# A change to a kernel

A Trainium2 kernel in raw Bass. Each change is traced through the code before it is run; then its result is given, and at the end why.

## The inputs

From the reference program:

~~~python
kernel_name = 'mk_gps_d2_gnn_r16_a771d1'
~~~

The reference program's inputs, by name, type and shape:

~~~text
x: float32 [625, 1024]
src: int32 [20000]
dst: int32 [20000]
edge_type_8: int32 [20000]
L0_gnn_weight: float32 [8, 1024, 1024]
L0_gnn_root: float32 [1024, 1024]
L0_gnn_bias: float32 [1024]
L0_gnn_w_gate: float32 [2048, 1024]
L0_gnn_b_gate: float32 [1024]
L0_mix_Wq: float32 [1024, 1024]
L0_mix_bq: float32 [1024]
L0_mix_Wk: float32 [1024, 1024]
L0_mix_bk: float32 [1024]
L0_mix_Wv: float32 [1024, 1024]
L0_mix_bv: float32 [1024]
L0_mix_Wo: float32 [1024, 1024]
L0_mix_bo: float32 [1024]
L0_ffn_q_nw: float32 [255, 1024]
L0_ffn_q_nb: float32 [255]
L0_ffn_q_w1: float32 [256, 1024, 16]
L0_ffn_q_b1: float32 [256, 16]
L0_ffn_q_w2: float32 [256, 16, 1024]
L0_ffn_q_b2: float32 [256, 1024]
L0_ffn_k_nw: float32 [255, 1024]
L0_ffn_k_nb: float32 [255]
L0_ffn_k_w1: float32 [256, 1024, 16]
L0_ffn_k_b1: float32 [256, 16]
L0_ffn_k_w2: float32 [256, 16, 1024]
L0_ffn_k_b2: float32 [256, 1024]
L0_ffn_v_nw: float32 [255, 1024]
L0_ffn_v_nb: float32 [255]
L0_ffn_v_w1: float32 [256, 1024, 16]
L0_ffn_v_b1: float32 [256, 16]
L0_ffn_v_w2: float32 [256, 16, 1024]
L0_ffn_v_b2: float32 [256, 1024]
L0_ffn_f_nw: float32 [255, 1024]
L0_ffn_f_nb: float32 [255]
L0_ffn_f_w1: float32 [256, 1024, 16]
L0_ffn_f_b1: float32 [256, 16]
L0_ffn_f_w2: float32 [256, 16, 1024]
L0_ffn_f_b2: float32 [256, 1024]
L1_gnn_W: float32 [1024, 1024]
L1_gnn_b: float32 [1024]
L1_mix_Wq: float32 [1024, 1024]
L1_mix_bq: float32 [1024]
L1_mix_Wk: float32 [1024, 1024]
L1_mix_bk: float32 [1024]
L1_mix_Wv: float32 [1024, 1024]
L1_mix_bv: float32 [1024]
L1_mix_Wo: float32 [1024, 1024]
L1_mix_bo: float32 [1024]
L1_ffn_index_b: int32 [128]
L1_ffn_index_t: int32 [128]
L1_ffn_sw1: float32 [512, 1024]
L1_ffn_sb1: float32 [512]
L1_ffn_sw2: float32 [512, 1024]
L1_ffn_sb2: float32 [512]
L1_ffn_sw3: float32 [1024, 512]
L1_ffn_sb3: float32 [1024]
L1_ffn_s_ln_g: float32 [512]
L1_ffn_s_ln_b: float32 [512]
L1_ffn_sg_w: float32 [1, 1024]
L1_ffn_sg_b: float32 [1]
L1_ffn_eg_w: float32 [8, 1024]
L1_ffn_eg_b: float32 [8]
L1_ffn_exp_bias: float32 [8]
L1_ffn_ew1: float32 [8, 512, 1024]
L1_ffn_eb1: float32 [8, 512]
L1_ffn_ew2: float32 [8, 512, 1024]
L1_ffn_eb2: float32 [8, 512]
L1_ffn_ew3: float32 [8, 1024, 512]
L1_ffn_eb3: float32 [8, 1024]
L1_ffn_sel_ln_g: float32 [512]
L1_ffn_sel_ln_b: float32 [512]
~~~

## The kernel

This version passes the check below. Parts that the changes do not touch are left out, as marked.

~~~python
from contextlib import ExitStack
import numpy as np
import concourse.bass as bass
from concourse import mybir
F32 = mybir.dt.float32
BF16 = mybir.dt.bfloat16
F32R = mybir.dt.float32r
I32 = mybir.dt.int32
U32 = mybir.dt.uint32
U16 = mybir.dt.uint16
F16 = mybir.dt.float16
ALU = mybir.AluOpType
ACT = mybir.ActivationFunctionType
AX_X = mybir.AxisListType.X
N = 625
T = 125
NT = N // T
HC = 313
NC2 = 2 * HC
D = 1024
P = 128
KC = D // P
R = 8
E = 20000
E_P = 125
BUCKETS = R * NT
PACK = 2 * P
HEAD = 64
LEAVES = 256
LEAF_W = 16
# ... lines 31 to 35 left out
RUNS = {"q": [(0, 9), (9, STEPS)], "k": [(0, STEPS)], "v": [(0, STEPS)], "f": [(0, STEPS)]}
# ... lines 37 to 41 left out
RING = 8
PAIRS = 4
PACKS = (E + BUCKETS * (PACK - 1)) // PACK
PACKS += PACKS % 2
HEADS = 16
# ... lines 47 to 51 left out
COLS = {}
_at = 0
for _name, _n in [("gnn0_b", 8), ("gate_b", 8), ("mix0_bq", 8), ("mix0_bo", 8),
                  ("q_nb", 2), ("k_nb", 2), ("v_nb", 2), ("f_nb", 2),
                  ("q_b1", GROUPS), ("k_b1", GROUPS), ("v_b1", GROUPS), ("f_b1", GROUPS),
                  ("row_leaf", GROUPS), ("rights", 2),
                  ("gnn1_b", 8), ("mix1_bq", 8), ("mix1_bo", 8),
                  ("sb1", 4), ("sb2", 4), ("sb3", 8), ("ln_g", 4), ("ln_b", 4)]:
# ... lines 60 to 68 left out
    return [(f"order_{f}", 1), (f"sorted_{f}", 1), (f"plan_{f}", 1)]
# ... lines 70 to 83 stand in the diff
    at = BESIDE.index((name, m))
    return range(at * PACKS // len(BESIDE), (at + 1) * PACKS // len(BESIDE))
AT, SLOT, JOB = {}, [], {}
def _job(name, i, slot):
    AT[name, i] = len(SLOT)
# ... lines 89 to 95 stand in the diff
                  + [("nodes_q0", 1), ("nodes_q1", 1), ("nodes_k0", 1), ("leaves_q", 2), ("nodes_k1", 1)]
# ... lines 97 to 104 left out
                  + [(f"ln2_in{_t}", 1) for _t in range(NT)] + [("x_turn", NT), ("agg_l1", 8), ("rowsum", 1)]
                  + [("ln2_back", NT), ("gcn", 8)] + mix_jobs(1)
# ... lines 107 to 113 stand in the diff
            _job(_name, _i, BESIDE.index((_name, _i)) % 2)
            _next = 1 + BESIDE.index((_name, _i)) % 2
# ... lines 116 to 118 left out
        if (_name, _i) in (("gate_x", 1), ("rel0", 1)):
# ... lines 120 to 128 left out
    for part, (first, last) in enumerate(RUNS[f]):
# ... lines 130 to 142 left out
class Count:
# ... lines 144 to 147 left out
    def next(self, by=1):
        self.n += by
        return self.now()
# ... lines 151 to 158 left out
    def leave(self, turns_left, per):
# ... lines 160 to 166 stand in the diff
    ctx = ExitStack()
    with ctx:
# ... lines 169 to 172 left out
        def rounded_view(name, of, n, skip=0):
            return nc.alloc_sbuf_tensor_at(name, [P, n], F32R, offset=at_byte[of] + 4 * skip)
        def sem(name):
            return ctx.enter_context(nc.semaphore(name))
        x_dram, res_dram, xn_dram = (nc.dram_tensor(n, (P, KC, NC2), F32).ap()
# ... lines 178 to 180 left out
        big = sb("big", [P, 7, 5120])
        ring = [sb(f"ring{i}", [P, 1024]) for i in range(RING)]
        asum_wide = sb("asum", [P, NT * NC2 + 2])
        asum = asum_wide[:, 0:NT * NC2].rearrange("p (t n) -> p t n", t=NT)
        tmp_a = sb("tmp_a", [P, 1024])
        tmp_b = sb("tmp_b", [P, 1024])
        mu = sb("mu", [P, NC2])
        rstd = sb("rstd", [P, NC2])
        ident = sb("ident", [P, P])
        ones = sb("ones", [P, P])
# ... lines 191 to 195 left out
        iota_n = sb("iota_n", [P, NC2])
        shifted = sb("shifted", [P, 2 * 2 * KC])
# ... lines 198 to 203 left out
        X, XN, B2, B3, B4, B5, B6 = (feat(i) for i in range(7))
        RES, NORMED = (X, XN), (XN, X)
        assert E == E_P * chunks
        packs = PACKS
        slots = 2 * packs
        area = big[:, 4:7, :].rearrange("p a n -> p (a n)")
# ... lines 210 to 216 stand in the diff
        place_i = area[0:E_P, 13120:13120 + chunks].bitcast(I32)
        edge_i = area[0:E_P, 13280:13280 + 3 * chunks].bitcast(I32).rearrange("p (a c) -> p a c", a=3)
# ... lines 219 to 221 left out
        before_b, in_part, in_all, packs_b, ends_b, first_b, packs_bi = (
            area[0:E_P, 14720 + BUCKETS * i:14720 + BUCKETS * (i + 1)] for i in range(7))
# ... lines 224 to 229 stand in the diff
        dst_hot = [asum_flat[:, 736 + NC2 * u:736 + NC2 * (u + 1)].bitcast(BF16).rearrange(
            "p (c n) -> p c n", c=2) for u in range(2)]
        pack_out = [asum_flat[0:T, 1990 + HC * u:1990 + HC * (u + 1)].bitcast(BF16) for u in range(2)]
        iota_h = asum_flat[:, 2616:2616 + HC].bitcast(F16)
# ... lines 234 to 240 left out
        def blocks_of(part):
# ... lines 242 to 257 stand in the diff
                return dense_slot[(5, m) if m < 5 else (2, m - 5)]
# ... lines 259 to 262 left out
        mean_parts = parts_view("mean", 0, 1)
# ... lines 264 to 297 left out
        def halves(ap):
            return ap.rearrange("p (h c) -> p h c", h=2)
# ... lines 300 to 303 left out
        product_ready = sem("product_ready")
        psum_free = [sem(f"psum_free{i}") for i in range(PAIRS)]
# ... lines 306 to 308 left out
        from_scalar = sem("from_scalar")
# ... lines 310 to 314 left out
        xn_rows_spilled = sem("xn_rows_spilled")
# ... lines 316 to 325 left out
        blank_ready = sem("blank_ready")
# ... lines 327 to 345 stand in the diff
        counts_back = sem("counts_back")
# ... lines 347 to 370 left out
        rows_free = sem("rows_free")
        rows_in = sem("rows_in")
        front_rows_in = sem("front_rows_in")
# ... lines 374 to 386 left out
        shared = sb("hid_plan_heads", [P, 1024])
# ... lines 388 to 394 stand in the diff
        leaf_i = sb("leaf_i", [P, 4, NT], I32)
# ... lines 396 to 446 left out
        ln_scale = [turns_ln[0:T, 28 + u:29 + u] for u in range(2)]
# ... lines 448 to 457 stand in the diff
# ... lines 458 to 478 left out
        moe_loads = [(eb_flat, eb12), (sel_gb, sel_rows), (eb3_sb, eb3)]
        def await_taken(eng, n):
            for s in range(PAIRS):
                if uses(n, s):
                    eng.wait_ge(psum_free[s], uses(n, s))
        def await_one(eng, n):
            eng.wait_ge(psum_free[SLOT[n]], uses(n, SLOT[n]) + 1)
# ... lines 486 to 545 left out
        def _(pool):
# ... lines 547 to 558 left out
            pool.dma_start(xn_rows_dram, rows_of_slot(2)).then_inc(xn_rows_spilled, 16)
            pool.wait_ge(places_ready, 1)
            for c in range(chunks):
                pool.indirect_dma_start(
# ... lines 563 to 585 stand in the diff
# ... lines 586 to 624 left out
            def heads_rest(hp):
                pool.wait_ge(heads_high, hp + 1)
                pool.tensor_tensor(blocks_of(heads_parts[1])[:, hp, :], B2[:, hp, :],
                                   blocks_of(heads_parts[0])[:, hp, :].bitcast(F32),
                                   ALU.subtract).then_inc(heads_low, 1)
# ... lines 630 to 694 left out
            await_taken(pool, JOB["turn_q"] + NT)
            rows_back_in("v", order_i[:, 3, :])
            await_taken(pool, JOB["scores"] + NT)
            pool.dma_start(tab, tree_tab).then_inc(tables_in, 16)
            pool.wait_ge(operands_ready, stage("found_f"))
            gather_b2("f")
            await_one(pool, output_job("f", 12))
            pool.dma_start(B3, x_dram).then_inc(x_back, 16)
# ... lines 703 to 717 stand in the diff
            pool.wait_ge(product_ready, AT["o1", KC - 1] + 1)
            for dst, src in pick_loads:
# ... lines 720 to 726 stand in the diff
        def _(pe):
# ... lines 728 to 730 left out
            def mm(o, lhsT, rhs, start, stop, inc=None):
                ins = pe.matmul(o, lhsT, rhs, start=start, stop=stop)
                if inc is not None:
                    ins.then_inc(inc, 1)
                elif held[0]:
                    ins.then_inc(pieces_used, held[0])
                    held[0] = 0
                return ins
            def begin(n=None):
                n = job.n if n is None else n
                if uses(n, SLOT[n]):
                    pe.wait_ge(psum_free[SLOT[n]], job.before(n))
                return ps[SLOT[n]]
            def taken_all():
                await_taken(pe, job.n)
# ... lines 746 to 750 left out
            def feature_major(lhs_rhs, between=()):
# ... lines 752 to 759 stand in the diff
                           product_ready if (k, h) == (last, 1) else None)
                job.next()
# ... lines 762 to 768 stand in the diff
                        ins = pe.matmul(acc[0:T, 512 * h:512 * h + HC], src_hot[n % 3][:, c, :],
                                        dst_hot[n % 2][:, c, HC * h:HC * (h + 1)], start=c == 0,
                                        stop=c == 1)
                ins.then_inc(product_ready, 1)
                job.next()
# ... lines 774 to 777 left out
            def split_rows(high, parts, wait, of_input=None, between=()):
# ... lines 779 to 781 left out
# ... lines 782 to 789 stand in the diff
# ... lines 790 to 804 left out
            def dense_rows(name, m, parts, of_input=None, between=()):
                split_rows(high_of(name, m), parts, lambda: weights_parted(name, m), of_input, between)
# ... lines 807 to 834 left out
            def weight_block(act, n_out=8, name=None):
                for m in range(n_out):
                    weight_rows(act, packs_beside(name, m))
# ... lines 838 to 891 left out
            def mix(layer):
                keys, values = k_tok[layer], v_tok[layer]
# ... lines 894 to 939 stand in the diff
# ... lines 940 to 1192 left out
            acc = begin()
# ... lines 1194 to 1200 stand in the diff
                   product_ready if h else None)
# ... lines 1202 to 1253 left out
        def _(act):
            told = Count()
            def out_taken(j):
                await_one(act, j)
            def out_ready_at(j):
                act.wait_ge(product_ready, j + 1)
                return ps[SLOT[j]]
# ... lines 1261 to 1280 left out
            def narrow(x):
                return halves(x[:, 0:NC2])
            def mix_tokens(layer):
# ... lines 1284 to 1293 left out
                for t in range(NT):
# ... lines 1295 to 1303 stand in the diff
                else:
                    for m in range(3):
# ... lines 1306 to 1350 stand in the diff
                at = dense_first + KC * DENSE.index(name) + m
                act.wait_ge(piece_in[at % RING], 16 * (at // RING + 1))
                if name == "gcn" and m >= 2:
                    act.wait_ge(product_ready, AT["gcn", m - 2] + 1)
# ... lines 1355 to 1361 left out
            def take_packs(name, m):
                for n in packs_beside(name, m):
                    j = AT["pack", n]
                    p = out_ready_at(j)
                    if n >= 2:
                        act.wait_ge(pack_added, n - 1)
                    act.activation(halves(pack_out[n % 2]), halves(p[0:T, :])[:, :, 0:HC],
                                   ACT.Copy).then_inc(psum_free[SLOT[j]], 1)
# ... lines 1370 to 1420 left out
            def take_block(name, m, dst, bias):
                j = AT[name, m]
                act.activation(halves(dst[:, m, :]), halves(out_ready_at(j)[:])[:, :, 0:HC], ACT.Identity,
                               bias=col[:, COLS[bias] + m:COLS[bias] + m + 1]).then_inc(psum_free[SLOT[j]], 1)
            await_taken(act, JOB["ln0_back4"] + 1)
            act.dma_start(xn_dram, XN).then_inc(xn_spilled, 16)
# ... lines 1427 to 1454 stand in the diff
                if m >= 2:
# ... lines 1456 to 1459 left out
                act.activation(high_slot[m % 2], ring[m][:], ACT.Copy).then_inc(high_ready, 1)
# ... lines 1461 to 1471 left out
            for r in range(R):
                for m in range(2):
                    weights_high(r, m)
                for m in range(KC):
                    p = out_ready_at(AT[f"agg{r}", m])
                    act.activation(halves(mean_high[:, m, :]), halves(p[:])[:, :, 0:HC],
                                   ACT.Copy).then_inc(sums_high, 1)
                if r == 0:
                    act.wait_ge(counts_stored, 16)
                    act.wait_ge(counts_added, 1)
                    for t in range(NT):
                        act.activation(x_high[:, t, :], tok(3)[:, t, :], ACT.Copy).then_inc(x_high_ready, 1)
                if r + 1 < R:
# ... lines 1485 to 1490 stand in the diff
                    weights_high(r, m)
                if r == 0:
                    act.wait_ge(heavy_x_in, 16)
                    act.activation(x_heavy_round, x_heavy, ACT.Copy).then_inc(heavy_x_ready, 1)
# ... lines 1495 to 1591 left out
        def _(v):
            job = Count()
            heard = Count()
            def product(rows=P):
                v.wait_ge(product_ready, job.now() + 1)
                p = pair(job.n, rows)
                job.next()
                return p
# ... lines 1600 to 1604 left out
            def freed():
                return psum_free[SLOT[job.n - 1]]
            def scalar_done():
                v.wait_ge(from_scalar, heard.next())
            def bias(name, k=0):
                return col[:, COLS[name] + k:COLS[name] + k + 1]
# ... lines 1611 to 1677 left out
            def turned_rest(j, t, had):
# ... lines 1679 to 1681 left out
# ... lines 1682 to 1688 stand in the diff
                v.drain()
                v.scalar_tensor_tensor(bias_rows[layer], bias_raw[layer], ident[0:2, 1:2],
                                       bias_high[layer].bitcast(F32), ALU.mult, ALU.subtract
                                       ).then_inc(bias_ready, 1)
# ... lines 1693 to 1696 left out
            def front_rest(name, m):
                v.wait_ge(front_high, FRONT_ORDER.index((name, m)) + 1)
                v.tensor_tensor(low_slot[m], ring[m][:], high_of(name, m).bitcast(F32),
                                ALU.subtract).then_inc(front_low, 1)
            def xn_rest(k):
                v.wait_ge(front_x_high, k + 1)
                v.tensor_tensor(mean_low[:, k, :], XN[:, k, :], mean_high[:, k, :].bitcast(F32),
                                ALU.subtract).then_inc(front_x_low, 1)
# ... lines 1705 to 1749 left out
            def mix_keys(layer):
# ... lines 1751 to 1764 left out
                else:
# ... lines 1766 to 1779 stand in the diff
                assert job.n == JOB[f"q{layer}_{m}"]
# ... lines 1781 to 1812 stand in the diff
# ... lines 1813 to 2023 left out
# ... lines 2024 to 2051 stand in the diff
                    return
                if n >= 2:
                    v.wait_ge(product_ready, AT["pack", n - 2] + 1)
                else:
# ... lines 2056 to 2061 stand in the diff
                for n in packs_beside(name, m):
                    b = v.value_load(pack_bucket[:, n:n + 1], min_val=0, max_val=BUCKETS - 1)
                    acc = counts[:, bass.ds(b * NC2, NC2)]
# ... lines 2065 to 2096 stand in the diff
            def add_counts(r):
                ins = v.tensor_tensor(all_counts, all_counts, counts[:, r * NT * NC2:(r + 1) * NT * NC2], ALU.add)
                if r == 1:
                    ins.then_inc(counts_added, 1)
# ... lines 2101 to 2320 left out
            await_taken(v, JOB["x_turn"] + NT)
            for m in range(KC):
                v.scalar_tensor_tensor(halves(rstd[:]), halves(mu[:]), bias("gnn1_b", m),
                                       product(), ALU.mult, ALU.add).then_inc(freed(), 1)
                v.drain()
# ... lines 2326 to 2331 stand in the diff
# ... lines 2332 to 2465 left out
def by_output(w):
    k, n = w.shape
    return w.reshape(k // P, P, n // P, P).transpose(2, 1, 0, 3).reshape(n // P, P, k)
# ... lines 2469 to 2475 left out
    first = by_output(w1.transpose(1, 0, 2).reshape(D, LEAVES * LEAF_W))
# ... lines 2477 to 2499 left out
def kernel(**a):
    import ml_dtypes
    import concourse.bacc as bacc
# ... lines 2503 to 2509 stand in the diff
        nw = a[f"L0_ffn_{f}_nw"]
        pieces.append(by_output(np.concatenate([nw, np.zeros((1, D), nw.dtype)], 0).T))
    tree_w = np.concatenate([tree_pieces(a[f"L0_ffn_{f}_w1"], a[f"L0_ffn_{f}_w2"]) for f in "qkvf"], 0)
# ... lines 2513 to 2524 left out
    wts = np.concatenate(pieces, 0)
# ... lines 2526 to 2538 left out
    cols = np.concatenate([tables[n] for n in COLS], 1)
    xT = np.concatenate([a["x"].T, np.zeros((D, NC2 - N), a["x"].dtype)], 1)
    xT = xT.reshape(KC, P, NC2).transpose(1, 0, 2)
    n_edges = a["src"].shape[0]
    chunks = n_edges // E_P
    edges = np.stack([a[n].reshape(E_P, chunks) for n in ("src", "dst", "edge_type_8")], 1)
    mix_rows = np.stack([np.concatenate([a[f"L{i}_mix_bk"], a[f"L{i}_mix_bv"]]) for i in range(2)])
    mix_rows = np.stack([mix_rows, mix_rows], 1)
    gate = np.concatenate([a["L1_ffn_sg_w"], a["L1_ffn_eg_w"]], 0)
    gate_cols = gate.T.reshape(KC, P, 9).transpose(1, 0, 2).reshape(P, 9 * KC)
    gate_rows = np.broadcast_to(np.concatenate(
        [a["L1_ffn_sg_b"], a["L1_ffn_eg_b"], a["L1_ffn_exp_bias"]]), (P, 17))
    eb12 = np.concatenate([a["L1_ffn_eb1"], a["L1_ffn_eb2"]], 1).reshape(1, -1)
# ... lines 2552 to 2554 left out
    tree = tree_matrix().reshape(2, P, LEAVES).transpose(1, 0, 2).astype(ml_dtypes.bfloat16)
    b2 = {f"b2_{f}": a[f"L0_ffn_{f}_b2"] for f in "qkvf"}
# ... lines 2557 to 2563 stand in the diff
    arrays = {k: np.ascontiguousarray(v) for k, v in arrays.items()}
# ... lines 2565 to 2569 left out
    first = 8 + 8 * R + 16 + 32 + 6
# ... lines 2571 to 2575 left out
~~~

## The check

Each version is built for the chip and then run in the instruction-level simulator with its race detector on. The run must end, and the outputs must be finite and agree with the reference within bounds. A version can fail by a data race, a semaphore race, a deadlock, NaN or inf, wrong values, a read of memory that it has not written, or a refusal by the build. The simulator fills memory that was never written with NaN and refuses most reads of bytes that still belong to an earlier tile.

## Change 1, to the kernel above

~~~diff
--- before.py
+++ after.py
@@ -70,14 +70,17 @@
 def step_jobs(f, part):
     first, last = RUNS[f][part]
     return [(f"steps_{f}{part}", 2 * (last - first))]
+ROOTS = 5
 def mix_jobs(layer):
-    jobs = [(f"k{layer}", 5), (f"v{layer}", 5), (f"ksum{layer}", 1), (f"kv{layer}", 8), (f"kcol{layer}", 1)]
-    for m in range(KC + 2):
+    jobs = [(f"k{layer}", 5), (f"v{layer}", 5), (f"kv{layer}", 8), (f"kcol{layer}", 1)]
+    for m in range(KC + 1):
         jobs += [(f"q{layer}_{m}", 1)] if m < KC else []
-        jobs += [(f"norm{layer}_{m - 1}", 1)] if 1 <= m <= KC else []
-        jobs += [(f"apply{layer}_{m - 2}", 2)] if m >= 2 else []
+        jobs += [("root", 0)] if (layer, m) == (0, KC) else []
+        jobs += [(f"norm{layer}_{m - 1}", 1), (f"apply{layer}_{m - 1}", 1)] if m else []
+    jobs += [("root", m) for m in range(1, ROOTS)] if layer == 0 else []
     return jobs + [(f"o{layer}", 8)]
-BESIDE = [("o0", m) for m in range(8)] + [("root", m) for m in range(8)]
+BESIDE = [("o0", m) for m in range(8)] + [("root", m) for m in range(ROOTS, 8)]
+SHARE = 4
 def packs_beside(name, m):
     if (name, m) not in BESIDE:
         return range(0)
@@ -89,7 +92,7 @@
     JOB.setdefault(name, len(SLOT))
     SLOT.append(slot)
 _next = 0
-for _name, _n in ([(f"ln0_back{_t}", 1) for _t in range(NT)] + [("gate_x", 8)] + mix_jobs(0) + [("root", 8)]
+for _name, _n in ([(f"ln0_back{_t}", 1) for _t in range(NT)] + [("gate_x", 8)] + mix_jobs(0) + [("root", m) for m in range(ROOTS, 8)]
                   + [(f"{k}{r}", n) for r in range(R) for k, n in (("cnt", 1), ("agg", 8), ("rel", 8))]
                   + [("gate", 8)]
                   + norm_jobs("ln1")
@@ -107,7 +110,7 @@
                   + norm_jobs("ln3") + [("shared", 8), ("sh_sums", 1), ("gather", 1), ("sh_squares", 1),
                      ("moe_sel", 1), ("so", 8), ("onehotT", 1), ("eb3", 1), ("hit", 1), ("coef", 1),
                      ("exp", 4 * EXPERTS), ("scat", 8)]):
-    for _i in range(_n):
+    for _i in [_n] if _name == "root" else range(_n):
         if packs_beside(_name, _i):
             for _p in packs_beside(_name, _i):
                 _job("pack", _p, 2 + _p % 2)
@@ -160,7 +163,7 @@
         self.turn = 0
         self.rounds = 0
         self.n += turns_left * per
-def gps_kernel(nc, x_tok, xT, wts, tree_w, tree_b2, tree_tab, edges, cols, mix_rows, head_rows, tree, ident_rows, gate_cols, gate_rows, eb12, eb3,
+def gps_kernel(nc, x_tok, xT, wts, tree_w, tree_b2, tree_tab, edges, cols, mix_rows, tree, ident_rows, gate_cols, gate_rows, eb12, eb3,
                sel_rows, idx_rows, idx_cols, out, chunks, n_pieces):
     piece_total = sum(n_pieces.values()) + 4 * 2 * STEPS
     dense_first = n_pieces["first"] + n_pieces["nodes_f"] + 4 * 2 * STEPS
@@ -210,7 +213,6 @@
         counts = area[0:T, 0:BUCKETS * HC].bitcast(U16)
         hot_flat = area[0:E_P, 0:BUCKETS * chunks]
         run_flat = area[0:E_P, 6400:6400 + BUCKETS * chunks]
-        passed_packs = area[0:1, 2048:2048 + packs * BUCKETS].rearrange("p (k b) -> p k b", k=packs)
         in_bucket = hot_flat.rearrange("p (b c) -> p b c", b=BUCKETS)
         place = run_flat.rearrange("p (b c) -> p b c", b=BUCKETS)
         records = area[0:E_P, 12800:12800 + 2 * chunks].rearrange("p (c a) -> p c a", a=2)
@@ -224,6 +226,7 @@
         pack_f = area[0:1, 15000:15000 + packs]
         pack_bucket = area[0:1, 15120:15120 + packs].bitcast(I32)
         asum_flat = asum_wide[:, 0:NT * NC2]
+        passed_packs = asum_flat[0:1, 0:packs // 2 * BUCKETS].rearrange("p (k b) -> p k b", b=BUCKETS)
         sorted_rec = asum_flat[:, 0:2 * slots].rearrange("p (c a) -> p c a", a=2)
         src_hot = [asum_flat[:, at:at + T].bitcast(BF16).rearrange("p (c j) -> p c j", c=2)
                    for at in (480, 480 + T, 2930)]
@@ -242,16 +245,18 @@
             return part[:, 0:KC * NC2].rearrange("p (k n) -> p k n", k=KC)
         high_slot = [rounded_view(f"high_{t}", t, 1024)[:] for t in ("tmp_a", "tmp_b")]
         dense_slot = {(b, i): rounded_view(f"dense_{b}_{i}", "big", 1024, 5120 * b + 1024 * i)[:]
-                      for b in (2, 3, 5) for i in range(5)}
+                      for b in (2, 5) for i in range(5)}
         front_slot = [rounded_view(f"front_{i}", "big", 1024, 5120 * 4 + at)[:] for i, at in enumerate(
-            [6400 + 1024 * i for i in range(6)] + [13280, 0, 1024, 2048])]
+            [6400 + 1024 * i for i in range(6)] + [13280, 1024, 2048])]
         def high_of(name, m):
             if name == "k0":
-                return front_slot[m if m < 6 else (6, 7)[m - 6]]
+                return front_slot[m] if m < 7 else dense_slot[2, 4]
             if name == "v0":
-                return front_slot[8 + m if m < 2 else m - 2]
+                return front_slot[7 + m if m < 2 else m - 2]
             if name == "q0":
-                return high_slot[1] if m == 0 else dense_slot[3, m % 5]
+                return high_slot[0] if m == 0 else dense_slot[2, (m - 1) % 5]
+            if name == "root" and m < ROOTS:
+                return dense_slot[2, 2 + m % 3]
             if name in ("gcn", "root"):
                 return high_slot[m % 2]
             if name == "k1":
@@ -327,19 +332,19 @@
         blank_stored = sem("blank_stored")
         in_part_ready = sem("in_part_ready")
         places_ready = sem("places_ready")
+        buckets_ready = sem("buckets_ready")
         records_stored = sem("records_stored")
         records_in = sem("records_in")
         onehots_ready = sem("onehots_ready")
         pack_added = sem("pack_added")
         gate_spilled = sem("gate_spilled")
-        res_spilled = sem("res_spilled")
+        mix_stored = [sem(f"mix_stored{i}") for i in range(2)]
         xn_spilled = sem("xn_spilled")
         heads_in = sem("heads_in")
         rel_ready = sem("rel_ready")
         sums_high = sem("sums_high")
         counts_done = sem("counts_done")
         high_ready = sem("high_ready")
-        heads_normed = sem("heads_normed")
         sources_ready = sem("sources_ready")
         counts_stored = sem("counts_stored")
         counts_added = sem("counts_added")
@@ -388,7 +393,6 @@
         hid = shared[:, 0:4 * T].rearrange("p (a t) -> p a t", a=4)
         plan = shared[0:1, 512:512 + 8 * STEPS].bitcast(I32).rearrange("p (f a s) -> p f a s", f=4, a=2)
         order_i = shared[:, 808:828].bitcast(I32).rearrange("p (f t) -> p f t", f=4)
-        head_of = shared[0:HEADS, :]
         x_heavy = shared[0:HEAVY, :]
         x_heavy_round = rounded_view("x_heavy_round", "hid_plan_heads", D)[0:HEAVY, :]
         rank_i = sb("rank_i", [P, 4, NT], I32)
@@ -448,10 +452,11 @@
         ln_var = [turns_ln[0:T, 30 + u:31 + u] for u in range(2)]
         stats = small[:, 80:86]
         aggr = small[:, 86:88]
-        head_sums = [big[:, 6, 3040:4080], asum_wide[:, 0:1040]]
-        bd = [s[:, 0:KC * P].rearrange("p (h c) -> p h c", h=KC) for s in head_sums]
-        key_sum = [s[:, KC * P:].rearrange("p (h c) -> p h c", h=KC) for s in head_sums]
-        head_norm = [mu[0:2, :], rstd[0:2, :]]
+        head_sums = [big[:, 6, 3040:4064], asum_wide[:, 0:1024]]
+        bd = [s.rearrange("p (h c) -> p h c", h=KC) for s in head_sums]
+        key_sum = tmp_b[:, 0:KC * P].rearrange("p (h c) -> p h c", h=KC)
+        head_norm = [mu, rstd]
+        HEADS_OF = (B3, B2)
         k_tok, v_tok = (tok(2), tok(3)), (tok(3), tok(4))
         probs = big[0:T, 4, 0:NT * NC2].rearrange("p (t n) -> p t n", t=NT)
         probsT = big[0:T, 2, 0:NT * NC2].rearrange("p (t n) -> p t n", t=NT)
@@ -563,23 +568,23 @@
                     rec_dram, bass.IndirectOffsetOnAxis(ap=place_i[:, c:c + 1].bitcast(U32), axis=0),
                     records[:, c, :], None).then_inc(records_stored, 16)
             pool.wait_ge(records_stored, 16 * chunks)
+            pool.wait_ge(buckets_ready, 1)
             pool.dma_start(sorted_rec.rearrange("p c a -> p (c a)"),
                            rec_dram.rearrange("(p c) a -> p (c a)", p=P)).then_inc(records_in, 16)
             pool.wait_ge(records_in, 16)
             for name, m in BESIDE:
                 for n in packs_beside(name, m):
+                    if n % SHARE == SHARE - 1:
+                        continue
                     if n >= 3:
                         pool.wait_ge(product_ready, AT["pack", n - 3] + 1)
                     for c in range(2):
                         ins = pool.tensor_scalar(src_hot[n % 3][:, c, :], iota_n[:, 0:T],
                                                  sorted_rec[:, 2 * n + c, 0:1], None, ALU.is_equal)
                     ins.then_inc(sources_ready, 1)
-                if (name, m) == ("root", 1):
-                    await_taken(pool, AT["o0", KC - 1] + 1)
-                    pool.dma_start(res_dram, B3).then_inc(res_spilled, 16)
-                if (name, m) == ("root", 4):
+                if (name, m) == ("root", ROOTS):
                     pool.wait_ge(xn_rows_spilled, 16)
-                    pool.wait_ge(res_spilled, 16)
+                    pool.wait_ge(product_ready, AT["o0", KC - 1] + 1)
                     pool.dma_start(rows_of_slot(3), xn_rows_dram).then_inc(xn_rows_back, 16)
             pool.wait_ge(pack_added, packs)
             pool.iota(heavy_id, [[1, NT]], base=1, channel_multiplier=R * NT,
@@ -703,15 +708,14 @@
             store_rows("f")
             rows_back_in("f", rank_i[:, 3, :])
             pool.dma_start(bias_raw[1], mix_rows[1]).then_inc(rows_in, 16)
-            pool.dma_start(head_of, head_rows).then_inc(rows_in, 16)
             at = LOW_BY_POOL.index(("q1", AHEAD))
             for name, m in LOW_BY_POOL[:at]:
                 weights_low(name, m)
             for m in range(KC):
                 weights_low(*IN_TURN[m + AHEAD])
-                if m >= 3:
-                    heads_rest(m - 3)
-            for hp in range(KC - 3, KC):
+                if m >= 2:
+                    heads_rest(m - 2)
+            for hp in range(KC - 2, KC):
                 heads_rest(hp)
             for name, m in IN_TURN[KC + AHEAD:2 * KC + AHEAD]:
                 weights_low(name, m)
@@ -720,7 +724,7 @@
                 pool.dma_start(dst, src).then_inc(picks_in, 16)
             for name, m in IN_TURN[2 * KC + AHEAD:]:
                 weights_low(name, m)
-            pool.wait_ge(rows_free, 2)
+            pool.wait_ge(rows_free, 1)
             for dst, src in moe_loads:
                 pool.dma_start(dst, src).then_inc(rows_in, 16)
         @block.tensor
@@ -752,8 +756,8 @@
                 acc = begin(job.n + len(between))
                 last = len(lhs_rhs) - 1
                 for k, (lhsT, rhs) in enumerate(lhs_rhs):
-                    if k < len(between):
-                        count_pack(between[k])
+                    for n in between[len(between) * k // KC:len(between) * (k + 1) // KC]:
+                        count_pack(n)
                     for h in range(2):
                         mm(acc[0:lhsT.free_size(), 512 * h:512 * h + HC], lhsT,
                            rhs[:, HC * h:HC * (h + 1)], k == 0, k == last,
@@ -762,7 +766,7 @@
             def count_pack(n):
                 assert job.n == AT["pack", n]
                 pe.wait_ge(onehots_ready, n + 1)
-                pe.wait_ge(sources_ready, n + 1)
+                pe.wait_ge(sources_ready, n + 1 - (n + 1) // SHARE)
                 acc = begin()
                 for c in range(2):
                     for h in range(2):
@@ -782,8 +786,8 @@
                 wait()
                 acc = begin(job.n + len(between))
                 for k in range(KC):
-                    if k < len(between):
-                        count_pack(between[k])
+                    for n in between[len(between) * k // KC:len(between) * (k + 1) // KC]:
+                        count_pack(n)
                     if of_input is not None:
                         of_input(min(k + 1, KC - 1))
                     for w, part in ((high, 0), (high, 1), (low, 0)):
@@ -894,46 +898,41 @@
                 for bias, name in enumerate("kv"):
                     dense_tokens(f"{name}{layer}", layer, bias)
                 taken_all()
-                pe.wait_ge(rows_in if layer else front_rows_in, 32)
-                acc = begin()
-                for t in range(NT):
-                    for h in range(2):
-                        mm(acc[0:1, 512 * h:512 * h + 512], ones[0:T, 0:1], keys[:, t, 512 * h:512 * h + 512],
-                           t == 0, t == NT - 1, product_ready if (t, h) == (NT - 1, 1) else None)
-                job.next()
                 for hp in range(KC):
                     acc = begin()
                     for t in range(NT):
                         mm(acc[:, 0:P], keys[:, t, P * hp:P * (hp + 1)], values[:, t, P * hp:P * (hp + 1)],
                            t == 0, t == NT - 1, product_ready if t == NT - 1 else None)
                     job.next()
-                await_one(pe, JOB[f"ksum{layer}"])
                 acc = begin()
                 for hp in range(KC):
-                    mm(acc[:, 2 * hp:2 * hp + 2], tmp_a[0:1, P * hp:P * (hp + 1)], ones[0:1, 0:2], True, True,
-                       product_ready if hp == KC - 1 else None)
+                    for t in range(NT):
+                        mm(acc[:, 2 * hp:2 * hp + 2], keys[:, t, P * hp:P * (hp + 1)], ones[0:T, 0:2],
+                           t == 0, t == NT - 1, product_ready if (hp, t) == (KC - 1, NT - 1) else None)
                 job.next()
-                for m in range(KC + 2):
+                for m in range(KC + 1):
                     if m < KC:
                         dense_rows(f"q{layer}", m, normed_parts if layer else mean_parts)
-                    if 1 <= m <= KC:
+                    elif layer == 0:
+                        dense_rows("root", 0, mean_parts)
+                    if m:
+                        hp = m - 1
+                        await_one(pe, JOB[f"kv{layer}"] + hp)
                         await_one(pe, JOB[f"kcol{layer}"])
-                        await_one(pe, JOB[f"q{layer}_{m - 1}"])
-                        feature_major([(key_sum[layer][:, m - 1, :], B2[:, m - 1, :])])
-                    if m >= 2:
-                        hp = m - 2
-                        pe.wait_ge(heads_normed, KC * layer + hp + 1)
-                        feature_major([(head_of[0:2, 0:P], head_norm[hp % 2])])
-                        await_one(pe, JOB[f"kv{layer}"] + hp)
-                        feature_major([(bd[layer][:, hp, :], B2[:, hp, :])])
-                taken_all()
+                        await_one(pe, JOB[f"q{layer}_{hp}"])
+                        feature_major([(key_sum[:, hp, :], HEADS_OF[layer][:, hp, :])])
+                        feature_major([(bd[layer][:, hp, :], HEADS_OF[layer][:, hp, :])])
                 if layer == 0:
-                    weight_block(B2, name="o0")
+                    for m in range(1, ROOTS):
+                        dense_rows("root", m, mean_parts)
+                await_one(pe, JOB[f"apply{layer}_{KC - 1}"])
+                if layer == 0:
+                    weight_block(B3, name="o0")
                 else:
                     for m in range(KC):
                         dense_rows("o1", m, heads_parts, None if m else lambda k: pe.wait_ge(heads_low, k + 1))
             mix(0)
-            for m in range(KC):
+            for m in range(ROOTS, KC):
                 dense_rows("root", m, mean_parts, between=packs_beside("root", m))
             taken_all()
             pe.wait_ge(xn_rows_back, 16)
@@ -1194,7 +1193,7 @@
             pe.transpose(acc[0:EXPERTS, 0:P], onehot, ident[:]).then_inc(product_ready, 1)
             job.next()
             await_one(pe, JOB["onehotT"])
-            pe.wait_ge(rows_in, 32 + 16 * len(moe_loads))
+            pe.wait_ge(rows_in, 16 + 16 * len(moe_loads))
             acc = begin()
             for h in range(2):
                 mm(acc[:, 512 * h:512 * h + 512], onehotT, eb3_sb[:, 512 * h:512 * h + 512], True, True,
@@ -1295,9 +1294,6 @@
                     j = JOB[f"v{layer}"] + t
                     act.activation(v_tok[layer][:, t, :], out_ready_at(j)[0:T, :],
                                    ACT.Copy).then_inc(psum_free[SLOT[j]], 1)
-                j = JOB[f"ksum{layer}"]
-                out_taken(JOB[f"k{layer}"] + NT - 1)
-                act.activation(tmp_a[0:1, :], out_ready_at(j)[0:1, :], ACT.Copy).then_inc(psum_free[SLOT[j]], 1)
                 if layer:
                     for m in range(AHEAD):
                         weights_rounded("q1", m)
@@ -1306,45 +1302,44 @@
                         front_rounded("q0", m)
             def mix_query(layer, m):
                 low_exp(JOB[f"q{layer}_{m}"], narrow, 0,
-                        JOB[f"q{layer}_{m - 1}"] if m else JOB[f"kcol{layer}"],
+                        JOB[f"q{layer}_{m - 1}"] if m else JOB[f"k{layer}"] + NT - 1,
                         bias=shifted[:, 2 * KC * layer + m:2 * KC * layer + m + 1])
-            def mix_apply(layer, hp):
-                j = JOB[f"apply{layer}_{hp}"]
-                p = out_ready_at(j)
-                out_taken(JOB[f"apply{layer}_{hp - 1}"] + 1 if hp else JOB[f"k{layer}"] + NT - 1)
-                act.activation(narrow(tmp_b), halves(p[:])[:, :, 0:HC],
-                               ACT.Copy).then_inc(psum_free[SLOT[j]], 1)
             def mix_heads(layer):
-                for m in range(KC + 2):
+                for m in range(KC + 1):
                     if m < KC:
-                        take_packs(f"q{layer}_{m}", 0)
                         mix_query(layer, m)
                         if layer:
                             weights_rounded(*IN_TURN[m + AHEAD])
-                        elif m + 3 < KC:
-                            front_rounded("q0", m + 3)
-                    if m >= 3 and layer:
-                        heads_rounded(m - 3)
-                    if m >= 2:
-                        mix_apply(layer, m - 2)
+                        else:
+                            front_rounded(*("q0", m + 3) if m + 3 < KC else ("root", m + 3 - KC))
+                    if m >= 2 and layer:
+                        heads_rounded(m - 2)
             def heads_rounded(hp):
-                out_taken(JOB[f"apply1_{hp}"] + 1)
+                out_taken(JOB[f"apply1_{hp}"])
                 act.activation(blocks_of(heads_parts[0])[:, hp, :], B2[:, hp, :],
                                ACT.Copy).then_inc(heads_high, 1)
             def front_rounded(name, m):
-                at = KC * {"k0": 1, "v0": 2, "q0": 3, "root": 5}[name] + m
+                at = KC * {"k0": 1, "v0": 2, "q0": 3, "root": 4 if m < ROOTS else 5}[name] + m
                 act.wait_ge(piece_in[at % RING], 16 * (at // RING + 1))
-                if name == "k0" and m == 7:
+                if (name, m) == ("k0", 7):
+                    act.wait_ge(xn_rows_spilled, 16)
+                if (name, m) == ("v0", 0):
                     act.wait_ge(bias_ready, 1)
                 if (name, m) == ("q0", 0):
-                    out_taken(JOB["k0"] + 3)
+                    out_taken(JOB["k0"] + NT - 1)
                 if (name, m) == ("q0", 1):
-                    act.wait_ge(product_ready, JOB["kv0"] + KC)
+                    act.wait_ge(product_ready, JOB["kcol0"] + 1)
                 if name == "q0" and m >= 6:
                     act.wait_ge(product_ready, JOB[f"q0_{m - 5}"] + 1)
-                if name == "root" and m < 2:
-                    out_taken(JOB["apply0_7"] + 1)
-                if name == "root" and m >= 2:
+                if name == "root" and m < 3:
+                    act.wait_ge(product_ready, JOB[f"q0_{m + 3}"] + 1)
+                elif name == "root" and m < ROOTS:
+                    act.wait_ge(product_ready, AT["root", m - 3] + 1)
+                elif (name, m) == ("root", ROOTS):
+                    act.wait_ge(product_ready, JOB["norm0_7"] + 1)
+                elif (name, m) == ("root", ROOTS + 1):
+                    out_taken(JOB["q0_7"])
+                elif name == "root":
                     act.wait_ge(product_ready, AT["root", m - 2] + 1)
                 act.activation(high_of(name, m), ring[m][:], ACT.Copy).then_inc(front_high, 1)
             def weights_rounded(name, m):
@@ -1427,28 +1422,35 @@
             for k in range(KC):
                 act.activation(mean_high[:, k, :], XN[:, k, :], ACT.Copy).then_inc(front_x_high, 1)
             for m in range(KC):
-                if m == 6:
-                    act.wait_ge(rows_free, 1)
+                if m == 5:
+                    act.wait_ge(places_ready, 1)
                     act.dma_start(bias_raw[0], mix_rows[0]).then_inc(front_rows_in, 16)
-                    act.dma_start(head_of, head_rows).then_inc(front_rows_in, 16)
-                    for k in range(4):
-                        front_rounded("k0", k)
+                for k in {5: range(3), 6: range(3, 6), 7: range(6, 7)}.get(m, ()):
+                    front_rounded("k0", k)
                 take_block("gate_x", m, B3, "gate_b")
-            for k in range(4, 7):
-                front_rounded("k0", k)
             await_taken(act, JOB["gate_x"] + KC + 1)
             act.dma_start(gate_dram, B3).then_inc(gate_spilled, 16)
             front_rounded("k0", 7)
             mix_tokens(0)
             mix_heads(0)
+            for m in range(ROOTS):
+                if m + 3 < ROOTS:
+                    front_rounded("root", m + 3)
+                take_block("root", m, B2, "gnn0_b")
+            def store_mixed(m):
+                await_one(act, AT["o0", m])
+                act.dma_start(res_dram[:, m, :], head_norm[m % 2][:]).then_inc(mix_stored[m % 2], 16)
             for m in range(KC):
                 take_packs("o0", m)
+                if m:
+                    store_mixed(m - 1)
                 if m in (5, 6):
-                    front_rounded("root", m - 5)
-            for m in range(KC):
+                    front_rounded("root", m)
+            for m in range(ROOTS, KC):
                 take_packs("root", m)
-                if m + 2 < KC:
-                    front_rounded("root", m + 2)
+                if m == ROOTS:
+                    store_mixed(KC - 1)
+                    front_rounded("root", KC - 1)
                 take_block("root", m, B2, "gnn0_b")
             def weights_high(r, m):
                 act.wait_ge(piece_in[m], 16 * ((6 * KC + KC * r) // RING + 1))
@@ -1485,6 +1487,8 @@
                     relation_counts(r + 1)
                 else:
                     act.wait_ge(counts_done, 1)
+                    for stored in mix_stored:
+                        act.wait_ge(stored, 16 * KC // 2)
                     act.dma_start(B4, res_dram).then_inc(res_back, 16)
                     act.dma_start(B5, gate_dram).then_inc(gate_back, 16)
                 for m in range(2, KC):
@@ -1682,7 +1686,7 @@
                 v.tensor_tensor(low, halves(ps[SLOT[j]][:])[:, :, 0:4 * T].rearrange("p h (k n) -> p h k n", k=4),
                                 high.bitcast(F32), ALU.subtract).then_inc(psum_free[SLOT[j]], 1)
             def part_bias(layer):
-                v.wait_ge(rows_in if layer else front_rows_in, 32)
+                v.wait_ge(rows_in if layer else front_rows_in, 16)
                 v.tensor_copy(bias_high[layer], bias_raw[layer])
                 v.tensor_tensor(bias_signs[layer], ident[0:2, 1:2].broadcast_to([2, P]),
                                 ident[0:2, 0:1].broadcast_to([2, P]), ALU.subtract)
@@ -1766,14 +1770,16 @@
                     for m in range(4, KC):
                         front_rest("v0", m)
             def mix_sums(layer):
-                job.next(NT + 1)
+                job.next(NT)
                 for hp in range(KC):
                     p = wide()
                     v.tensor_copy(bd[layer][0:HEAD, hp, 0:HEAD], p[0:HEAD, 0:HEAD])
                     v.tensor_copy(bd[layer][HEAD:P, hp, HEAD:P], p[HEAD:P, HEAD:P]).then_inc(freed(), 1)
                 sums = wide()[:, 0:2 * KC].rearrange("p (h c) -> p h c", c=2)
-                v.tensor_copy(key_sum[layer][0:HEAD, :, 0], sums[0:HEAD, :, 0])
-                v.tensor_copy(key_sum[layer][HEAD:P, :, 1], sums[HEAD:P, :, 1]).then_inc(freed(), 1)
+                for first, last in ((0, HEAD), (HEAD, P)):
+                    ins = v.tensor_copy(key_sum[first:last, :, first:last],
+                                        sums[first:last, :, 0:1].broadcast_to([HEAD, KC, HEAD]))
+                ins.then_inc(freed(), 1)
                 if layer:
                     end_parts(heads_parts)
             def mix_query(layer, m):
@@ -1781,32 +1787,32 @@
                 p = product()
                 scalar_done()
                 at = KC * (2 * layer + 1) + m
-                v.scalar_tensor_tensor(halves(B2[:, m, :]), p, shifted[:, at:at + 1],
+                v.scalar_tensor_tensor(halves(HEADS_OF[layer][:, m, :]), p, shifted[:, at:at + 1],
                                        halves(tmp_a[:, 0:NC2]), ALU.add, ALU.max).then_inc(freed(), 1)
             def mix_norm(layer, hp):
                 of = head_norm[hp % 2]
-                v.tensor_scalar(halves(of), product(2), 1e-6, None,
+                v.tensor_scalar(halves(of[:]), product(), 1e-6, None,
                                 ALU.max if layer == 0 else ALU.add).then_inc(freed(), 1)
                 v.drain()
-                v.reciprocal(of, of).then_inc(heads_normed, 1)
+                v.reciprocal(of[:], of[:])
+                v.drain()
             def mix_apply(layer, hp):
                 assert job.n == JOB[f"apply{layer}_{hp}"]
-                await_one(v, job.n)
-                job.next()
-                v.tensor_tensor(halves(B2[:, hp, :]), product(), halves(tmp_b[:, 0:NC2]),
+                v.tensor_tensor(halves(HEADS_OF[layer][:, hp, :]), product(), halves(head_norm[hp % 2][:]),
                                 ALU.mult).then_inc(freed(), 1)
             def mix_heads(layer):
-                for m in range(KC + 2):
+                for m in range(KC + 1):
                     if m < KC:
                         mix_query(layer, m)
-                        if layer == 0 and m + 2 < KC:
-                            front_rest("q0", m + 2)
-                        if layer == 0 and m < 4:
-                            v.memset(area[0:T, 3130 * m:3130 * (m + 1)], 0.0)
-                    if 1 <= m <= KC:
+                        if layer == 0:
+                            front_rest(*("q0", m + 2) if m + 2 < KC else ("root", m + 2 - KC))
+                    elif layer == 0:
+                        job.next()
+                    if m:
                         mix_norm(layer, m - 1)
-                    if m >= 2:
-                        mix_apply(layer, m - 2)
+                        mix_apply(layer, m - 1)
+                    if layer == 0 and m < 4:
+                        v.memset(area[0:T, 3130 * m:3130 * (m + 1)], 0.0)
             def route_signs(f, nt):
                 assert job.n == JOB[f"nodes_{f}{nt}"]
                 v.tensor_scalar(halves(signs[f][:, nt, :]), product(), bias(f"{f}_nb", nt), 0.0, ALU.add,
@@ -2024,28 +2030,31 @@
             v.scalar_tensor_tensor(place_f, place_f, float(slots), bucket_f, ALU.mult, ALU.add)
             v.drain()
             v.tensor_copy(place_i, place_f).then_inc(places_ready, 1)
-            v.tensor_tensor(passed_packs, ends_b[0:1, :].unsqueeze(1).broadcast_to([1, packs, BUCKETS]),
-                            iota_n[0:1, 0:packs].unsqueeze(2).broadcast_to([1, packs, BUCKETS]), ALU.is_le)
-            v.drain()
-            v.tensor_reduce(pack_f, passed_packs, AX_X, ALU.add)
-            v.drain()
-            v.tensor_scalar(pack_f, pack_f, float(BUCKETS - 1), None, ALU.min)
-            v.drain()
-            v.tensor_copy(pack_bucket, pack_f).then_inc(rows_free, 1)
-            for m in range(6):
+            for m in range(3):
+                front_rest("k0", m)
+            part_bias(0)
+            for m in range(3, 7):
                 front_rest("k0", m)
             end_parts(mean_parts)
             v.wait_ge(product_ready, AT["gate_x", KC - 1] + 1)
             v.wait_ge(xn_spilled, 16)
-            for k in range(4):
+            for k in range(KC):
                 xn_rest(k)
-            front_rest("k0", 6)
-            for k in range(4, KC):
-                xn_rest(k)
-            part_bias(0)
             front_rest("k0", 7)
             v.wait_ge(blank_stored, 16)
             v.tensor_copy(iota_h, iota_n[:])
+            v.drain()
+            half = packs // 2
+            for first in (0, half):
+                of_packs = [1, half, BUCKETS]
+                v.tensor_tensor(passed_packs, ends_b[0:1, :].unsqueeze(1).broadcast_to(of_packs),
+                                iota_n[0:1, first:first + half].unsqueeze(2).broadcast_to(of_packs), ALU.is_le)
+                v.drain()
+                v.tensor_reduce(pack_f[:, first:first + half], passed_packs, AX_X, ALU.add)
+                v.drain()
+            v.tensor_scalar(pack_f, pack_f, float(BUCKETS - 1), None, ALU.min)
+            v.drain()
+            v.tensor_copy(pack_bucket, pack_f).then_inc(buckets_ready, 1)
             v.drain()
             def pack_onehots(n):
                 if n >= packs:
@@ -2056,6 +2065,8 @@
                     v.wait_ge(records_in, 16)
                 for c in range(2):
                     rec = sorted_rec[:, 2 * n + c, :]
+                    if n % SHARE == SHARE - 1:
+                        v.tensor_scalar(src_hot[n % 3][:, c, :], iota_h[:, 0:T], rec[:, 0:1], None, ALU.is_equal)
                     ins = v.tensor_scalar(dst_hot[n % 2][:, c, :], iota_h, rec[:, 1:2], None, ALU.is_equal)
                 ins.then_inc(onehots_ready, 1)
             def add_packs(name, m):
@@ -2065,32 +2076,41 @@
                     j = AT["pack", n]
                     pack_onehots(n + 2)
                     v.wait_ge(psum_free[SLOT[j]], uses(j, SLOT[j]) + 1)
+                    if n:
+                        v.wait_ge(pack_added, n)
                     v.tensor_tensor(acc, acc, pack_out[n % 2], ALU.add).then_inc(pack_added, 1)
-                    v.drain()
                     job.next()
             job.n = JOB["k0"]
             v.wait_ge(xn_rows_spilled, 16)
             mix_keys(0)
             await_taken(v, JOB["v0"] + NT)
             v.memset(head_sums[0], 0.0)
+            v.memset(tmp_b[:], 0.0)
             front_rest("q0", 0)
             v.drain()
             mix_sums(0)
             front_rest("q0", 1)
             mix_heads(0)
+            for m in range(2, ROOTS):
+                front_rest("root", m)
+            job.next(ROOTS - 1)
             pack_onehots(0)
             pack_onehots(1)
             for m in range(KC):
                 add_packs("o0", m)
-                v.tensor_scalar(halves(B3[:, m, :]), product(), bias("mix0_bo", m), None,
+                if m >= 2:
+                    v.wait_ge(mix_stored[m % 2], 16 * (m // 2))
+                v.tensor_scalar(halves(head_norm[m % 2][:]), product(), bias("mix0_bo", m), None,
                                 ALU.add).then_inc(freed(), 1)
                 if m in (5, 6):
-                    front_rest("root", m - 5)
-            for m in range(KC):
+                    front_rest("root", m)
+            for m in range(ROOTS, KC):
                 add_packs("root", m)
                 job.next()
-                if m + 2 < KC:
-                    front_rest("root", m + 2)
+                if m == ROOTS:
+                    front_rest("root", KC - 1)
+            for stored in mix_stored:
+                v.wait_ge(stored, 16 * KC // 2)
             assert job.n == JOB["cnt0"]
             v.tensor_copy(rel_round[:, NT * NC2:], iota_n[0:T, 0:2])
             v.tensor_copy(ones_round, ones[:])
@@ -2326,6 +2346,8 @@
                 v.tensor_tensor(RES[1][:, m, :], RES[1][:, m, :], rstd[:], ALU.add)
                 v.drain()
             mix_keys(1)
+            v.memset(tmp_b[:], 0.0)
+            v.drain()
             mix_sums(1)
             mix_heads(1)
             for m in range(KC):
@@ -2503,7 +2525,9 @@
     from concourse.bass_utils import run_bass_kernel_spmd
     a = {k: np.asarray(v) for k, v in a.items()}
     pieces = [by_output(a["L0_gnn_w_gate"][D:]), by_row(a["L0_mix_Wk"]), by_row(a["L0_mix_Wv"]),
-              by_output(a["L0_mix_Wq"]), by_output(a["L0_mix_Wo"]), by_output(a["L0_gnn_root"])]
+              by_output(a["L0_mix_Wq"])]
+    root = by_output(a["L0_gnn_root"])
+    pieces += [root[:ROOTS], by_output(a["L0_mix_Wo"]), root[ROOTS:]]
     pieces += [by_output(a["L0_gnn_weight"][r]) for r in range(R)]
     pieces.append(by_output(a["L0_gnn_w_gate"][:D]))
     for f in "qkvf":
@@ -2557,7 +2581,7 @@
     x_rows = np.zeros((P, NT, D), a["x"].dtype)
     x_rows[:T] = a["x"].reshape(NT, T, D).transpose(1, 0, 2)
     arrays = dict(x_rows=x_rows, xT=xT, wts=wts, tree_w=tree_w, **b2, tree_tab=tree_tables(), edges=edges, cols=cols, mix_rows=mix_rows,
-                  head_rows=np.repeat(np.eye(HEADS, dtype=np.float32), HEAD, axis=1), tree=tree,
+                  tree=tree,
                   ident=np.eye(P, dtype=np.float32), gate_cols=gate_cols, gate_rows=gate_rows,
                   eb12=eb12, eb3=a["L1_ffn_eb3"], sel_rows=sel_rows, idx_rows=idx_rows,
                   idx_cols=idx_cols)
~~~

### Trace

1. Hunks, in order.
- Job tables: `ksum` removed, `apply` one step earlier, root 0 to 4 moved into the mix, `BESIDE` cut to 11 entries, `SHARE = 4`.
- `head_rows` dropped. `passed_packs` moves from `area` to `asum_flat`.
- Rounded weights: `dense_slot` loses block 3; k0, q0 and early root are re-homed.
- Semaphores: `buckets_ready` and two `mix_stored` added; `res_spilled` and `heads_normed` removed.
- `key_sum` goes to `tmp_b`, `head_norm` becomes all of `mu`/`rstd`, layer 0 heads move to B3.
- Pool: skips every fourth `src_hot`, waits `buckets_ready`, no longer stores B3.
- PE: packs spread over k, `kcol` from keys directly, root beside the mix.
- Scalar: order of rounding, per-block stores to `res_dram`.
- Vector: bucket table later, shared one-hots, a drain replaced by a wait, memsets of `tmp_b`.
- Host: piece order, `head_rows` removed.

2. Job order. For layer 0, m=0 gives q0; m=1 gives q1, norm0, apply0; m=8 gives root 0, norm7, apply7; then root 1 to 4, then o0. PE issues `dense_rows("root", 0, ...)` at m=8 before norm7. Vector calls `job.next()` there before `mix_norm(0, 7)`, later `job.next(ROOTS - 1)` for 4 jobs. `mix_sums` skips NT instead of NT+1, matching the missing `ksum`. The three agree.

3. Pieces. The host gives 32 to 36 for root 0–4, 37–44 for o0, 45–47 for root 5–7. `front_rounded` computes 8*4+m = 32..36 and 8*5+5 = 45, modulo 8 equal to m, so `ring[m]` is right. PE consumes in the same order. Rounding and subtraction both run q0 0–7, root 0–7. The loader and `FRONT_ORDER` are left out.

4. Do B2 results overwrite live root weights? Root 0..4 sit in block 2 at words 2048, 3072, 4096, 2048, 3072. `take_block` writes B2 rows of 626 words: root 3 at 1878–2504, root 4 at 2504–3130. Row 3 hits root 3's own weights, but only after that product. Row 4 touches root 3's and root 4's, both multiplied by then. Rows 0–2 end at 1878, over q0_6 and q0_7 (slots 0 and 1), finished before root 0. For reloading, root 0 replaces q0_3 and waits for `q0_3`'s product; root 1 and 2 wait for q0_4 and q0_5; root 3 and 4 wait for root 0 and 1. Closed.

5. k0 piece 7 lies at block 2 words 4096–5120, where the key tile 4 belongs. Rounding first waits `xn_rows_spilled`; key tile 4 is written after its own product, the last reader. q0_1 onwards waits for `kcol0`, the last reader of the keys. B3 holds the values until `kv`; Vector writes heads there only after taking all eight `kv` products.

6. tmp_a and tmp_b. q0_0 goes to tmp_a after `out_taken(JOB["k0"] + NT - 1)`; `low_exp` fills tmp_a only once q0_0's product is ready. tmp_b is zeroed after `await_taken(v, JOB["v0"] + NT)`, drained, then filled. Root 5 returns to tmp_b after norm0_7, root 6 to tmp_a after q0_7 is taken, root 7 to tmp_b after root 5's product.

7. `kcol` accumulation: eight groups of five matmuls in one bank. Each `start` clears the bank's written-bits. The Trainium skill's PSUM page says bits are cleared, not data, and warns about two groups open at once; here t is innermost, so each group ends before the next opens. The copies then read columns 0,2,..14 broadcast to [64, 8, 64], starting at partitions 0 and 64. The block-diagonal `key_sum` gives every row of a head its denominator, so multiplying by `head_norm` on 128 rows is right.

8. Norm chain: write, drain, reciprocal, drain, multiply. The skill's VectorE page warns that same-engine reads can be stale without such ordering; the drains stand between. PE reads B3 in norm and apply before `mix_apply` overwrites block hp, since the apply product follows norm in PE order.

9. Bucket table. packs = 30200 // 256 = 117, made 118; half = 59. `passed_packs` covers 59*40 = 2360 words of the flat buffer, clear of `iota_h` at 2616, after `blank_stored`. `ends_b` at 14880 is untouched by the front slot ending at 14304 and by head sums ending there. Pool's `sorted_rec` load waits `buckets_ready`, so it cannot overwrite. Does this make a cycle? Vector needs k0_7 rounded, which needs gate_x and `xn_rows_spilled`; Pool issued that spill earlier. No cycle.

10. Shared one-hots. For n=3 PE waits sources 4-1 = 3; for n=4, 4; for n=7, 6; n=117 gives 118-29 = 89. Pool skips 3, 7, .., 115: matches. Vector writes pack 3 after pack 1's product, past pack 0 which held that slot. Pool writes pack 6 after product 3. `onehots_ready` covers Vector's part.

11. Drain replaced: `v.wait_ge(pack_added, n)` before add n. Adds 0..n-1 produce n, so a repeated bucket is ordered. The last add loses its drain; the next Vector read of `counts` lies in lines left out. Pool still waits for all 118.

12. Stores. Vector at m=2 waits `mix_stored[0]` at 16, from store 0, issued by Scalar after `take_packs("o0", 1)`. m=7 waits 48 on the other; store 7 is issued in root 5; final waits ask 64 = 4*16. At most one store is in flight per semaphore, as the DMA page advises. The reload into B4 waits both. Pool refills slot 3 after o0's last product, the last reader of B3.

13. Packs: 10 or 11 per entry over eight k: 11*k//8 gives 0,1,2,4,5,6,8,9,11, all counted once and in order. o0 and root use slots 0/1 and packs 2/3 (root 5 has index 8, slot 0).

14. Layer 1: `rows_in` becomes 16 and 16+16*3, `rows_free` 1, all consistent with the removed load and increment. Heads 0–6 are rounded in the loop as before; Pool's `heads_rest` covers 0–7. `tmp_b` is zeroed after the keys and drained.

15. Weighing: no printed line fails. The riskiest new access is the root output over block 2's weights, closed by `out_ready_at` with the waits on root m-3. Remaining doubt lies in the unprinted loader and the reader of `counts` after the last add. The forecast is a pass.

Verdict before the run: it passes the check (chance of passing: 76 in 100).

### Result

The version failed with a data race.

~~~text
RaceCondition: Single-core race (core 0)
WRITE(tmp_b) without proper synchronization with prior op READ(tmp_b) which is DVE instruction #1584, but this WRITE is only synchronized with DVE instructions through #1583.
Prior Instruction I-27614 : DVE TensorScalarPtr wait:S[from_scalar]>=195 out=[dt.float32@big_set+18432:[[35840, 125], [1, 1024]]] in=[dt.float32@pair1_set:[[1024, 125], [1, 1024]], 1, dt.float32@tmp_b_set:[[1024, 125], [1, 1024]]] op0=AluOpType.add reverse0=False op1=AluOpType.max reverse1=False apply_transpose=False is_tensor_scalar_addr=False is_scalar_tensor_tensor=True is_tensor_tensor_scan=False negate_second_output=False  update:S[psum_free1]++1
Current Instruction I-27626 : DVE Memset out=[dt.float32@tmp_b_set:[[1024, 128], [1, 1024]]] mode=Const constant=0 
Prior Instruction Traceback:
  File
~~~

## Why change 1 failed

Another version passed the same check. Against the failing version:

~~~diff
--- before.py
+++ after.py
@@ -2346,6 +2346,7 @@
                 v.tensor_tensor(RES[1][:, m, :], RES[1][:, m, :], rstd[:], ALU.add)
                 v.drain()
             mix_keys(1)
+            v.drain()
             v.memset(tmp_b[:], 0.0)
             v.drain()
             mix_sums(1)
~~~

The call site prints `mix_keys(1)` and then the added `v.memset(tmp_b[:], 0.0)`, with no wait or drain between them. The message names the pair. The earlier DVE instruction reads `tmp_b` ([125, 1024]) and `pair1` and writes `big`; by that shape and its output it is a key-tile step of `mix_keys(1)`, likely tile 3. The later one is the DVE memset of `tmp_b`. The memset is ordered only through #1583, while the read is #1584.

The deciding rule comes from the message: program order on Vector alone does not order a write after an earlier read. The new `v.drain()` after the memset orders later copies, not that earlier read. Layer 0 has `await_taken(v, JOB["v0"] + NT)` before its memset, and that wait covers the increments of the key tiles.

Before the change, `key_sum` lay in `head_sums`, and Scalar's layer 1 write of `tmp_b` waited with `out_taken(... JOB[f"k{layer}"] + NT - 1)`. The removed `mix_apply` took that wait along.

The repair's `v.drain()` before the memset supplies the missing order, so it cures what the checker reports. On a chip the harm is unclear and not run: the VectorE page measures stale read-after-write on one engine and does not settle write-after-read.

The trace in hindsight. Step 14 went wrong: "`tmp_b` is zeroed after the keys and drained." It took program order after `mix_keys(1)` for synchronization and counted a drain that stands on the far side of the memset. Step 6 checked `tmp_b` only in layer 0, where `await_taken(v, JOB["v0"] + NT)` precedes the memset, and did not ask for its counterpart in layer 1. Step 15's "no printed line fails" falls with step 14: the printed `v.memset(tmp_b[:], 0.0)` after `mix_keys(1)` is the line that fails.

The body of `mix_keys` is partly left out, yet the diff gave the clue. The deleted Scalar `mix_apply` guarded `tmp_b` with `JOB[f"k{layer}"] + NT - 1`, which marks Vector's taking of the key tiles as the last use of that buffer. Setting the two memset sites side by side shows a wait at one and none at the other. Step 8 demanded drains for the norm chain; the same demand was not made here. The recounted numbers in steps 3, 4, 9, 10, 12 and 13 hold, and the trace named no second fault.

To carry over. When a change moves a buffer's new writer onto the engine that last read it, look for a wait or drain between that read and the first write, separately at each call site. A wait that went with a deleted writer on another engine shows which read needs ordering.
